# A change to a kernel

A Trainium2 kernel in raw Bass. Each change is traced through the code before it is run; then its result is given, and at the end why.

## The inputs

The reference program's inputs, by name, type and shape:

~~~text
x: float32 [8, 256, 512]
ctx_2048: float32 [8, 256, 512]
mask_BxS2_bk0: bool [8, 256]
L0_xattn_q_w: float32 [512, 512]
L0_xattn_q_b: float32 [512]
L0_xattn_k_w: float32 [512, 512]
L0_xattn_k_b: float32 [512]
L0_xattn_v_w: float32 [512, 512]
L0_xattn_v_b: float32 [512]
L0_xattn_k_img_w: float32 [512, 512]
L0_xattn_k_img_b: float32 [512]
L0_xattn_v_img_w: float32 [512, 512]
L0_xattn_v_img_b: float32 [512]
L0_xattn_o_w: float32 [512, 512]
L0_xattn_o_b: float32 [512]
L0_xattn_norm_q_w: float32 [512]
L0_xattn_norm_k_w: float32 [512]
L0_xattn_norm_k_img_w: float32 [512]
L0_ffn_gate_weight: float32 [64, 512]
L0_ffn_w_gate: float32 [64, 512, 192]
L0_ffn_w_up: float32 [64, 512, 192]
L0_ffn_w_down: float32 [64, 192, 512]
L1_ffn_gate_w: float32 [1408, 512]
L1_ffn_up_w: float32 [1408, 512]
L1_ffn_down_w: float32 [512, 1408]
L1_ffn_gate_s: float32 [1408]
L1_ffn_up_s: float32 [1408]
L1_ffn_down_s: float32 [512]
~~~

## The kernel

This version passes the check below. Parts that the changes do not touch are left out, as marked.

~~~python
from contextlib import ExitStack
import numpy as np
import concourse.bass as bass
from concourse import mybir
F32 = mybir.dt.float32
F32R = mybir.dt.float32r
F16 = mybir.dt.float16
I32 = mybir.dt.int32
U32 = mybir.dt.uint32
U8 = mybir.dt.uint8
ALU = mybir.AluOpType
ACT = mybir.ActivationFunctionType
AX = mybir.AxisListType
P = 128
B, S, D = 8, 256, 512
T = B * S
NT = T // P
TPB = S // P
# ... lines 19 to 21 left out
E, K, I = 64, 8, 192
NBLK = T * K // P + E
GB = 4
# ... lines 25 to 28 left out
F, FC = 1408, 1408 // P
# ... lines 30 to 32 left out
class Steps:
    def __init__(self, nc, ctx, name, names, lag=4):
        self.sem, self.names, self.lag, self.at = ctx.enter_context(nc.semaphore(name)), names, lag, 0
# ... lines 36 to 43 left out
    def wait(self, eng, unit, name):
        eng.wait_ge(self.sem, self.value(unit, name))
def apart(eng, sem):
    eng.sem_inc(sem, 1)
class Chain:
    def __init__(self, nc, ctx, name, eng=None):
        self.sem, self.n, self.eng = ctx.enter_context(nc.semaphore(name)), 0, eng
# ... lines 51 to 54 left out
def project(nc, x_in, xT_in, ctxT_in, wT_in, rows_in, X, qT, kT, V, ident, scratch, spare_row):
# ... lines 56 to 58 left out
    with ExitStack() as ctx:
        sb = lambda name, shape, dt=F32: ctx.enter_context(nc.sbuf_tensor(name, shape, dt))
        ps = lambda name, shape, dt=F32: ctx.enter_context(nc.psum_tensor(name, shape, dt))
        sem = lambda name: ctx.enter_context(nc.semaphore(name))
# ... lines 63 to 77 left out
        s_rows, s_o, s_id, s_mean_w, s_eps, s_apart = sem("p_rows"), sem("p_o"), sem("p_id"), sem("p_mean_w"), sem("p_eps"), sem("p_apart")
# ... lines 79 to 93 left out
        def _(eng):
# ... lines 95 to 117 left out
            eng.dma_start(three, rows_in[0:3, :].unsqueeze(0).to_broadcast([P, 3, D])).then_inc(s_rows, 16)
            context(1)
            eng.dma_start(two[:, :, :], rows_in[3:5, :].unsqueeze(0).to_broadcast([P, 2, D])).then_inc(s_rows, 16)
            tokens(0)
            residual(0)
            eng.dma_start(o_row, rows_in[5:6, :].to_broadcast([P, D])).then_inc(s_o, 16)
# ... lines 124 to 132 left out
        def _(eng):
# ... lines 134 to 142 left out
            eng.wait_ge(s_o, 16)
            for t in tiles:
# ... lines 145 to 148 left out
                eng.tensor_tensor(X[:, t, :], X[:, t, :], o_row, ALU.add)
        @block.tensor
        def _(eng):
            for x in (peK, peV, peQ, peKT, peQT):
                x.start(eng)
            def products(psum, high, low, w, first, ready):
                for c in range(DC):
                    if first:
# ... lines 157 to 279 left out
        def _(eng):
# ... lines 281 to 297 left out
            def k_bias(t):
                peK.wait(eng, t, "k")
                dveK.done(eng.tensor_tensor(pk[:, :], pk[:, :], k_row, ALU.add), "kb")
# ... lines 301 to 303 left out
            def v_bias(t):
                peV.wait(eng, t, "v")
                dveV.done(eng.tensor_tensor(V[:, t, :], pv[:, :], v_row, ALU.add), "vb")
            def q_scaled(t):
                peQ.wait(eng, t, "q")
                poolR.wait(eng, tile[t], "rstd")
                dveQ.done(eng.scalar_tensor_tensor(pq[t % 2][:, :], pq[t % 2][:, :], rstd[:, tile[t]:tile[t] + 1], q_row, ALU.mult, ALU.add), "qb")
# ... lines 311 to 316 left out
            def moments(t):
                eng.wait_ge(s_x[t // 4], 16)
                apart(eng, s_apart)
# ... lines 320 to 322 left out
                apart(eng, s_apart)
# ... lines 324 to 363 left out
    return [s_qw, s_mean, s_centred, s_high, s_low, s_mean_w, s_eps, s_id, s_o, s_rows] + [x.sem for x in (peK, peV, peQ, peKT, peQT, dveC, dveX, dveV, dveK, dveQ, dveS, actC, actX, actK, actQ, actKT, actQT, poolR)]
def attend(nc, a, used_up, qT, kT, V, Wraw, Wo, ident, y_dram, ffn_gu, ffn_d):
    GH, PAIR, UNITS = range(HG), 2, B * DC
# ... lines 367 to 370 left out
    with ExitStack() as ctx:
# ... lines 372 to 374 left out
        prob = sb("prob", [P, BUFS, PAIR, TPB, S])
        probT = sb("probT", [P, 2, HG, TPB, S])
        pS = [ps(f"pS{i}", [P, PAIR, TPB, S]) for i in range(2)]
        pT = [ps(f"pT{j}", [P, TPB, S]) for j in range(PAIR)]
        pO = [ps(f"pO{j}", [P, S]) for j in range(2)]
        peS, peO = Steps(nc, ctx, "a_peS", ["S"]), Steps(nc, ctx, "a_peO", ["O"])
# ... lines 381 to 391 left out
        def _(eng):
# ... lines 393 to 395 left out
            rest = y_dram.rearrange("(n p) d -> n p d", p=P)[T * K // P:NBLK]
            eng.wait_ge(s_zero, 1)
            for n in range(NBLK - T * K // P):
# ... lines 399 to 403 left out
            eng.wait_ge(s_rest, 16 * (NBLK - T * K // P))
# ... lines 405 to 411 left out
        def _(eng):
            for x in (peS, peT, peO):
                x.start(eng)
            def scores(s):
                u, x, b, g = place_of(s)
                actE.wait(eng, s - 2, "E")
                for h in range(TPB):
                    for i in range(PAIR):
                        rows = bass.ts(x * PAIR + i, HD)
                        m = eng.matmul(pS[s % 2][:, i, h, :], qT[rows, g, b * S + h * P:b * S + (h + 1) * P], kT[rows, g, bass.ts(b, S)],
                                       start=True, stop=True)
                peS.done(m, "S")
# ... lines 424 to 442 left out
            for s in slots:
                if s < SLOTS:
                    scores(s)
# ... lines 446 to 450 left out
        def _(eng):
            for x in (dveM, dveR, dveT):
                x.start(eng)
            for s in slots:
                if s < SLOTS:
                    peS.wait(eng, s, "S")
# ... lines 457 to 473 left out
        def _(eng):
            for x in (actE, actT, actO):
                x.start(eng)
            for s in slots:
# ... lines 478 to 495 left out
                if s % PAIRS == 0 and 0 <= s // PAIRS - 3 < UNITS:
                    u = s // PAIRS - 3
                    peO.wait(eng, u, "O")
                    actO.done(eng.activation(qT[:, u % DC, bass.ts(u // DC, S)], pO[u % 2][:, :], ACT.Copy), "O")
        @block.gpsimd
        def _(eng):
            poolN.start(eng)
            eng.memset(zero[:, :], 0.0).then_inc(s_zero, 1)
            for s in range(SLOTS):
                dveR.wait(eng, s, "R")
                for i in range(PAIR):
                    w = prob[:, s % BUFS, i, :, :]
                    poolN.done(eng.tensor_tensor(w, w, inv[:, s % BUFS, i, :].unsqueeze(2).to_broadcast([P, TPB, S]), ALU.mult), f"N{i}")
# ... lines 509 to 512 left out
def by_unit(eng, one, n, unroll, peel):
    assert (n - peel) % unroll == 0 and peel % unroll == 0
    with eng.Fori(0, (n - peel) // unroll) as i:
        for u in range(unroll):
            one(i * unroll + u, u, lambda k: True)
    for t in range(n - peel, n):
        one(t, t % unroll, lambda k, t=t: t + k < n)
def route(nc, a, h_dram, X, qT, Wo, L, mask16, cum16, m8, ident):
    tiles, HBUF = range(NT), 4
    THREE = ((0, 0), (0, 1), (1, 0))
    with ExitStack() as ctx:
        sb = lambda name, shape, dt=F32: ctx.enter_context(nc.sbuf_tensor(name, shape, dt))
        ps = lambda name, shape, dt=F32: ctx.enter_context(nc.psum_tensor(name, shape, dt))
        sem = lambda name: ctx.enter_context(nc.semaphore(name))
# ... lines 527 to 532 left out
        s_r, s_h, s_half, s_apart = sem("r_r"), [sem(f"r_h{i}") for i in range(HBUF)], sem("r_half"), sem("r_apart")
# ... lines 534 to 536 left out
        dveB = Steps(nc, ctx, "r_dveB", ["l", "top", "rest", "mask", "cum"])
# ... lines 538 to 618 left out
        def _(eng):
# ... lines 620 to 625 left out
            def residual(t):
                peO.wait(eng, t, "o")
                dveX.done(eng.tensor_tensor(X[:, t, :], po[t % 2][:, :], X[:, t, :], ALU.add), "x")
                dveX.wait(eng, t, "x")
                apart(eng, s_apart)
# ... lines 631 to 641 left out
            def best(t):
                dveB.wait(eng, t, "l")
                apart(eng, s_apart)
                dveB.done(eng.max(m8[:, t, :], L[:, t, :]), "top")
            def others(t):
                dveB.wait(eng, t, "top")
                apart(eng, s_apart)
                dveB.done(eng.match_replace(rest[:, :], m8[:, t, :], L[:, t, :], -3e38), "rest")
            def chosen(t):
                dveB.wait(eng, t, "rest")
                dveB.done(eng.tensor_tensor(mask16[:, t, :], L[:, t, :], rest[:, :], ALU.not_equal), "mask")
            def counted(t):
                dveB.wait(eng, t, "mask")
                if t == 0:
                    dveB.done(eng.tensor_copy(cum16[:, 0, :], mask16[:, 0, :]), "cum")
                else:
                    dveB.done(eng.tensor_tensor(cum16[:, t, :], cum16[:, t - 1, :], mask16[:, t, :], ALU.add), "cum")
# ... lines 659 to 674 left out
def place(nc, a, W, Wgu, ffn_gu, s_ffn, L, mask16, cum16, m8, slot8, w8, blk_tok, endb, blk_tab, tab_dram):
    ROUND = 1.5 * 2.0 ** 23
    with ExitStack() as ctx:
        sb = lambda name, shape, dt=F32: ctx.enter_context(nc.sbuf_tensor(name, shape, dt))
        ps = lambda name, shape, dt=F32: ctx.enter_context(nc.psum_tensor(name, shape, dt))
        sem = lambda name: ctx.enter_context(nc.semaphore(name))
        before, ones16 = sb("before", [P, P], F16), sb("ones16", [P, P], F16)
        nblk, one_e, end, first16 = sb("nblk", [P, E]), sb("one_e", [P, E]), sb("end", [P, E]), sb("first16", [P, E], F16)
        key, key8 = sb("key", [P, NT, E]), sb("key8", [P, NT, K])
        slot_f, blk_f, row_f, step = [sb(n, [P, NT, K]) for n in ("slot_f", "blk_f", "row_f", "step")]
        it_i, it_row, it_blk = sb("it_i", [P, NTAB + 1], I32), sb("it_row", [P, P], F16), sb("it_blk", [P, NTAB + 1], F16)
        tok_i, tok_half = sb("tok_i", [P, NT], I32), sb("tok_half", [P, NT])
        hotr, hotb = sb("hotr", [P, 2, K, P], F16), sb("hotb", [P, 2, K, NTAB + 1], F16)
        b_i, b_f, be, tab = sb("b_i", [P, 2], I32), sb("b_f", [P, 2, 2]), sb("be", [P, 2, 2]), sb("tab", [P, 2, 2], I32)
        new, le = sb("new", [P, 2]), sb("le", [P, 4, E])
        e8, total, winv = sb("e8", [P, NT, K]), sb("total", [P, NT]), sb("winv", [P, NT])
# ... lines 691 to 693 left out
        found = [sb(f"found{n}", [P, NT, K]) for n in range(2)]
# ... lines 695 to 700 left out
        s_tab, s_tab2, s_apart = sem("l_tab"), sem("l_tab2"), sem("l_apart")
# ... lines 702 to 704 left out
        def _(eng):
# ... lines 706 to 723 left out
            eng.tensor_tensor(marked[:, :, :], mask16[:, :, :], order[:, :].unsqueeze(1).to_broadcast([P, NT, E]), ALU.mult).then_inc(s_mark, 1)
        @block.tensor
        def _(eng):
# ... lines 727 to 734 left out
            for i in range(2):
                eng.matmul(prank[i][:, :], ones16[:, :], first16[:, :].unsqueeze(1).to_broadcast([P, 8, E]),
                           start=False, stop=True).then_inc(s_slot, 1)
            for t in range(NT):
                dveH.wait(eng, t, "hot")
                actH.wait(eng, t, "hot")
                for k in range(K):
                    m = eng.matmul(plist[:, :], hotr[:, t % 2, k, :], hotb[:, t % 2, k, :], start=t == 0 and k == 0, stop=t == NT - 1 and k == K - 1)
                peL.done(m, "list")
        @block.scalar
        def _(eng):
# ... lines 746 to 753 left out
            for t in range(NT):
                peL.wait(eng, t - 2, "list")
                for k in range(K - STEPS(t)):
# ... lines 757 to 772 left out
        def _(eng):
            dveH.start(eng)
            link = Chain(nc, ctx, "l_dvec", eng)
            eng.tensor_tensor(e8[:, :, :], m8[:, :, :], m8[:, :, 0:1].to_broadcast([P, NT, K]), ALU.subtract)
            eng.tensor_tensor(L[:, :, :], L[:, :, :], m8[:, :, 0:1].to_broadcast([P, NT, E]), ALU.subtract).then_inc(s_sub, 1)
# ... lines 778 to 780 left out
            link(eng.tensor_scalar(nblk[:, :], nblk[:, :], (P - 1) / 2, 1.0 / P, ALU.add, ALU.mult))
            link(eng.tensor_scalar(nblk[:, :], nblk[:, :], ROUND, -ROUND, ALU.add, ALU.add))
            link(eng.tensor_tensor_scan(end[:, :], one_e[:, :], nblk[:, :], 0.0, ALU.mult, ALU.add))
            eng.tensor_tensor(first16[:, :], end[:, :], nblk[:, :], ALU.subtract).then_inc(s_first, 1)
            eng.tensor_copy(endb[:, :], end[:, :])
            for i in range(2):
                eng.wait_ge(s_slot, i + 1)
                half = slice(i * 8, i * 8 + 8)
                link(eng.scalar_tensor_tensor(key[:, half, :], prank[i][:, :].rearrange("p (t e) -> p t e", e=E), SLOT_TOP, mask16[:, half, :], ALU.add, ALU.mult))
# ... lines 790 to 792 left out
            link(eng.tensor_scalar(slot_f[:, :, :], key8[:, :, :], -1.0, SLOT_TOP, ALU.mult, ALU.add))
            link(eng.tensor_scalar(blk_f[:, :, :], slot_f[:, :, :], -(P - 1) / 2, 1.0 / P, ALU.add, ALU.mult))
            link(eng.tensor_scalar(blk_f[:, :, :], blk_f[:, :, :], ROUND, -ROUND, ALU.add, ALU.add))
            eng.tensor_scalar(step[:, :, :], blk_f[:, :, :], -1.0, -0.5, ALU.mult, ALU.add).then_inc(s_step, 1)
            link(eng.scalar_tensor_tensor(row_f[:, :, :], blk_f[:, :, :], -float(P), slot_f[:, :, :], ALU.mult, ALU.add))
            eng.wait_ge(s_iota, 1)
            link(eng.tensor_tensor(le[:, :, :], end[:, :].unsqueeze(1).to_broadcast([P, 4, E]),
                                   b_f[:, :, :].rearrange("p i v -> p (i v)").unsqueeze(2).to_broadcast([P, 4, E]), ALU.is_le))
# ... lines 801 to 816 left out
            def with_experts():
                eng.wait_ge(s_mark, 1)
                link(eng.tensor_tensor(both[:, :, :], part[:, :, :], marked[:, :, :], ALU.add))
# ... lines 820 to 831 left out
            def weighted():
                link(eng.tensor_tensor(bits[0][:, :, :], bits[0][:, :, :], bits[1][:, :, :], ALU.bitwise_or))
                link(eng.tensor_tensor(w8[:, :, :], bits[0][:, :, :].bitcast(F32), winv[:, :].unsqueeze(2).to_broadcast([P, NT, K]), ALU.mult))
            for t in range(NT):
                peL.wait(eng, t - 2, "list")
                for k in range(K):
                    eng.tensor_scalar(hotr[:, t % 2, k, :], it_row[:, :], row_f[:, t, k:k + 1], tok_half[:, t:t + 1], ALU.is_equal, ALU.mult)
                for k in range(K - STEPS(t), K):
# ... lines 840 to 861 left out
class ExpertWeights:
    def __init__(self, nc, ctx, both, a):
        sb = lambda name, shape, dt=F32: ctx.enter_context(nc.sbuf_tensor(name, shape, dt))
        sem = lambda name: both.enter_context(nc.semaphore(name))
# ... lines 866 to 894 left out
    def raw_free(self, eng, n, s_apart):
        for low in (self.s_low_gu, self.s_low_d):
            eng.wait_ge(low, n + 1)
            apart(eng, s_apart)
    def ready_d(self, eng, n):
        eng.wait_ge(self.s_low_d, n + 1)
def used_groups(eng, endb):
    end = eng.value_load(endb[0:1, E - 1:E], min_val=T * K // P, max_val=NBLK)
    return eng.snap((end + GB - 1) // GB, min_val=T * K // P // GB, max_val=NBLK // GB)
def each_group(eng, begin, groups, one):
    least, four = T * K // P // GB, 4
    if begin < least:
        with eng.Fori(begin, least) as i:
            one(i)
    with eng.Fori(0, (NBLK // GB - least) // four) as n:
        first = eng.snap(n * four + least, min_val=least, max_val=NBLK // GB - four)
        with eng.If(first < groups):
            with eng.Fori(0, four) as j:
                i = eng.snap(first + j, min_val=least, max_val=NBLK // GB - 1)
                with eng.If(i < groups):
                    one(i)
# ... lines 916 to 918 left out
    eng.wait_ge(s_root, 1)
    link(eng.reciprocal(lnp[:, :, 0], lnp[:, :, 0]))
    link(eng.scalar_tensor_tensor(lnp[:, :, 1], mv[:, :, 0], -1.0, lnp[:, :, 0], ALU.mult, ALU.mult))
def experts(nc, block, ctx, h_dram, y_dram, W, Wgu, ffn_d, X, slot8, w8, spares, low_bits, s_ffn, s_over, blk_tok, endb, blk_tab, ident):
    with ExitStack() as held_here:
        sb = lambda name, shape, dt=F32: held_here.enter_context(nc.sbuf_tensor(name, shape, dt))
        ps = lambda name, shape, dt=F32: held_here.enter_context(nc.psum_tensor(name, shape, dt))
        sem = lambda name: ctx.enter_context(nc.semaphore(name))
        idx = [sb(f"idx{n}", [P, GB], U32) for n in range(2)]
        identr, s_identr = sb("identr", [P, P], F32R), sem("m_identr")
        hidTl = sb("hidTl", [P, 2, P], F32R)
        xg, xT = sb("xg", [P, GB, D], F32R), [sb(f"bxT{h}", [P, 2, DC, P], F32R) for h in "hl"]
        act_g, hid, hidTm, y = sb("act_g", [P, 2, I]), sb("hid", [P, 2, I]), sb("hidTm", [P, 2, 2, P], F32R), sb("y", [P, 2, D])
        px, pg, ph, py = [[ps(f"m_{n}{i}", [P, D]) for i in range(2)] for n in ("x", "g", "h", "y")]
        s_g, s_apart = [sem(f"m_g{u}") for u in range(GB)], sem("m_apart")
        s_y, s_clear = [sem(f"m_y{u}") for u in range(2)], sem("m_clear")
        held = spares[:, :, :].rearrange("p i (n d) -> p (i n) d", d=D)
        rounds = [range(WORDS * r, min(WORDS * (r + 1), FC)) for r in range(len(WORDS_AT))]
        s_words, dveD = [sem(f"m_words{r}") for r in range(len(rounds))], Steps(nc, ctx, "m_dveD", ["words"])
        peX, peG = Steps(nc, ctx, "m_peX", ["xT"]), Steps(nc, ctx, "m_peG", ["g"])
        peH, peY = Steps(nc, ctx, "m_peH", ["hT"]), Steps(nc, ctx, "m_peY", ["y"])
        dveX, dveH, dveT = Steps(nc, ctx, "m_dveX", ["xTl"]), Steps(nc, ctx, "m_dveH", ["h"]), Steps(nc, ctx, "m_dveT", ["hTc", "hTl"])
        actX, actS = Steps(nc, ctx, "m_actX", ["xTh"]), Steps(nc, ctx, "m_actS", ["silu"])
        actT, actY = Steps(nc, ctx, "m_actT", ["hTh"]), Steps(nc, ctx, "m_actY", ["y"])
# ... lines 943 to 949 stand in the diff
        def entry(eng, b):
            e = eng.value_load(blk_tab[0:1, bass.ds((b + 2) * 2, 1)], min_val=0, max_val=E - 1)
            return e, eng.snap(e % NWB, min_val=0, max_val=NWB - 1)
        def begun(eng, b, most=E - NWB):
            return eng.value_load(blk_tab[0:1, bass.ds((b + 2) * 2 + 1, 1)], min_val=0, max_val=most)
        def split_next(eng, e, first, part):
            with eng.If(e > 0):
                n = e + (NWB - 1)
                peY.wait(eng, first - 1, "y")
                part(eng, n, n % NWB)
        @block.sync
        def _(eng):
            def one(b, u):
                e = begun(eng, b)
                actY.wait(eng, b, "y")
                eng.dma_start(y_dram[bass.ts(b, P), :], y[:, u % 2, :]).then_inc(s_y[u % 2], 16)
                with eng.If(e > 0):
                    with eng.If(e < E - NWB):
                        W.landed(eng, W.s_landing[NWB], e + 1)
                        with eng.If(e < E - NWB - 1):
                            W.raw_free(eng, e + 1, s_apart)
                            W.load(eng, begun(eng, b, E - NWB - 2) + (NWB + 1), (e + 1) % NWB, W.s_landing[NWB])
            def stores(i):
                for u in range(GB):
                    one(i * GB + u, u)
# ... lines 975 to 978 left out
            W.raw_free(eng, 0, s_apart)
            W.load(eng, NWB, 0, W.s_landing[NWB])
            W.landed(eng, W.s_landing[NWB], 1)
            W.raw_free(eng, 1, s_apart)
# ... lines 983 to 999 left out
        def _(eng):
# ... lines 1001 to 1003 left out
            def gather(i, u, half):
# ... lines 1005 to 1007 left out
                apart(eng, s_apart)
# ... lines 1009 to 1016 left out
            ends = [eng.value_load(endb[0:1, E - K + k:E - K + k + 1], min_val=E - K + k + 1, max_val=NBLK) for k in early]
# ... lines 1018 to 1022 left out
            least, four = T * K // P // GB, 4
# ... lines 1024 to 1026 left out
            with eng.Fori(0, (NBLK // GB - least) // four) as n:
                first = eng.snap(n * four + least, min_val=least, max_val=NBLK // GB - four)
                with eng.If(first < groups):
                    with eng.Fori(0, four // 2) as j:
                        for half in range(2):
                            i = eng.snap(first + j * 2 + half, min_val=least, max_val=NBLK // GB - 1)
# ... lines 1033 to 1036 left out
            for k in early:
                eng.wait_ge(s_y[0], (ends[k] + 1) // 2 * 16 + 16)
                eng.wait_ge(s_y[1], ends[k] // 2 * 16 + 16)
                apart(eng, s_apart)
                for i in firsts:
                    n = k * TPB + i
                    if n >= AHEAD:
                        eng.wait_ge(s_early[n % AHEAD], n // AHEAD * 16)
# ... lines 1045 to 1047 left out
                    apart(eng, s_apart)
                    eng.indirect_dma_start(raw_rows[n % len(raw_rows)], None, y_dram, bass.IndirectOffsetOnAxis(ap=slot8[:, i, k:k + 1], axis=0)).then_inc(s_early[n % AHEAD], 16)
# ... lines 1050 to 1052 left out
        def _(eng):
# ... lines 1054 to 1095 left out
            def one(i, u, before, following):
                b = i * GB + u
                needed = needs(b + 1, following[0])
                turn(b + 2, (u + 2) % GB, i + 1 + (u + 2) // GB)
                gate_up(b + 1, (u + 1) % GB, *following, needed)
                after = entry(eng, b + 2)
                turn_hidden(b, u)
                if before is not None:
                    down(b - 1, (u - 1) % GB, *before)
                return after
            kept = [(eng.alloc_register(f"m_e{n}"), eng.alloc_register(f"m_buf{n}")) for n in range(3)]
            def group(i, before, this, following):
                for u in range(GB):
                    after = one(i, u, before, following)
# ... lines 1110 to 1118 left out
            down(eng.snap(used * GB - 1, min_val=T * K // P - 1, max_val=NBLK - 1), GB - 1, *taken()[0])
        @block.vector
        def _(eng):
# ... lines 1122 to 1156 left out
            def one(b, u, before, first):
                turned(b + 2, u + 2)
                if first and u == 0:
                    W.low_gu(eng, 2, 2)
                e = begun(eng, b - 1)
                split_next(eng, before, b - 2, W.low_d)
                split_next(eng, e, b - 1, W.low_gu)
                hidden(b + 1, u + 1)
                lows(b, u)
                if first and u == 0:
                    W.low_d(eng, 2, 2)
                return e
            def blocks(i, first):
                before = begun(eng, i * GB - 2)
                for u in range(GB):
                    before = one(i * GB + u, u, before, first)
# ... lines 1173 to 1199 left out
            for k in early:
                for i in firsts:
                    n = k * TPB + i
                    eng.wait_ge(s_early[n % AHEAD], (n // AHEAD + 1) * 16)
                    if k > 0:
                        dveE.wait(eng, 0, f"k{k - 1}_{i}")
                    dveE.done(eng.scalar_tensor_tensor(X[:, i, :], raw_rows[n % len(raw_rows)], w8[:, i, k:k + 1], X[:, i, :], ALU.mult, ALU.add), f"k{k}_{i}")
        @block.scalar
        def _(eng):
# ... lines 1209 to 1228 left out
            def one(i, u, before, first):
                b = i * GB + u
                turned(b + 2, u + 2)
                if first and u == 0:
                    W.high_gu(eng, 2, 2)
                    W.high_d(eng, 2, 2)
                e = begun(eng, b - 1)
                split_next(eng, before, b - 2, W.high_d)
                split_next(eng, e, b - 1, W.high_gu)
                silu(b + 1, u + 1)
                highs(b, u)
                if not (first and u == 0):
                    out(b - 1, (u - 1) % GB, None if first and u < 3 else i * 32 + (u + 1) // 2 * 16)
                return e
# ... lines 1243 to 1248 left out
            def group(i, first):
                before = begun(eng, i * GB - 2)
                for u in range(GB):
                    before = one(i, u, before, first)
            group(0, True)
            each_group(eng, 1, used, lambda i: group(i, False))
            last = eng.snap(used * GB - 1, min_val=T * K // P - 1, max_val=NBLK - 1)
            out(last, GB - 1, eng.snap(used * 32, min_val=T * K // P * 8, max_val=NBLK * 8))
        return dveE
def finish(nc, block, ctx, a, out, y_dram, X, spares, spare, slot8, w8, Wgu, ffn_d, low_bits, s_ffn, s_over, added, ident):
    TI, fs, GUB = range(TPB), range(FC), 3
    downs = [(i, f) for i in TI for f in fs]
    TURN_AT = FC + 5
    ADDS = {0: 2, 1: 3, 2: 2, 3: 1, 4: 1, 8: 1}
    GATHERS = {1: 1, 2: 2, 3: 1, 4: 1, 5: 1, 6: 1, 7: 1}
    GATHERS_2, GATHERS_3 = {0: 2, 1: 2, 2: 2, 3: 1}, {4: 1, 5: 1, 6: 1, 7: 1, 8: 1, 9: 1, 10: 2}
    with ExitStack() as held_here:
        sb = lambda name, shape, dt=F32: held_here.enter_context(nc.sbuf_tensor(name, shape, dt))
        ps = lambda name, shape, dt=F32: held_here.enter_context(nc.psum_tensor(name, shape, dt))
        sem = lambda name: ctx.enter_context(nc.semaphore(name))
        Wdn = sb("ffn_d", [P, FC, D], F32R)
        hT = [sb(f"hT_{h}", [P, FC, S], F32R) for h in ("high", "low")]
        G = sb("G", [P, TPB, K, D])
        memT, mem = sb("memT_sb", [P, DC, S]), sb("mem_sb", [P, TPB, D])
        open8, neg, valid = sb("mask_b", [P, B, S], U8), sb("neg", [P, S]), sb("valid", [P, B])
        stats, mv, lnp = sb("n_stats", [P, TPB, 6]), sb("n_mv", [P, TPB, 2]), sb("n_lnp", [P, TPB, 2])
        stats4, mv4, lnp4 = sb("n_stats4", [P, TPB, 6]), sb("n_mv4", [P, TPB, 2]), sb("n_lnp4", [P, TPB, 2])
        xn = spare[0].rearrange("p (i d) -> p i d", i=TPB)
        x3T = spare[1].rearrange("p (i c n) -> p i c n", i=TPB, c=DC)
        x4T = [sb(f"x4T_{h}", [P, DC, S], F32R) for h in ("high", "low")]
        score, nmax, tot, inv = sb("score", [P, TPB, S]), sb("nmax", [P, TPB, 2]), sb("mtot", [P, TPB]), sb("minv", [P, TPB])
        pr, prT = sb("mp", [P, TPB, S]), sb("mpT", [P, TPB, TPB, P])
        gs, us, ds_ = sb("gate_s", [P, FC]), sb("up_s", [P, FC]), sb("down_s", [P, D])
        gl, hid, o = sb("gl", [P, 2, S]), sb("f_hid", [P, 2, S]), sb("f_o", [P, TPB, D])
        ones, minus_half = sb("f_ones", [P, 1]), sb("minus_half", [P, TPB])
        odd_f, odd, exact = sb("odd_f", [P, D]), sb("odd", [P, 1]), sb("exact", [1, 1], I32)
        px, py = [[ps(f"f_{n}{i}", [P, D]) for i in range(2)] for n in ("x", "y")]
        pgu, psc = [ps(f"f_g{i}", [P, D]) for i in range(GUB)], ps("f_sc", [P, TPB, S])
        ppT = px[0][:, :].rearrange("p (i n) -> p i n", i=TPB)
        s_g, s_m, s_s, s_apart = [[sem(f"f_g{i}_{k}") for k in range(K)] for i in TI], sem("f_m"), sem("f_s"), sem("f_apart")
        s_mem, s_o = sem("f_mem"), [sem(f"f_o{i}") for i in TI]
        s_odd, s_sum, s_exact = sem("f_odd"), sem("f_sum"), sem("f_exact")
        each = lambda *names: [f"{n}{i}" for n in names for i in TI]
        poolH = Steps(nc, ctx, "f_poolH", [f"l{f}" for f in fs])
        poolR, poolR4 = Steps(nc, ctx, "f_poolR", ["eps", "rstd"]), Steps(nc, ctx, "f_poolR4", ["eps4", "rstd4"])
        peC = Steps(nc, ctx, "f_peC", each("x3T", "s", "pT", "r", "x4T"))
        peG, peY = Steps(nc, ctx, "f_peG", [f"g{f}" for f in fs]), Steps(nc, ctx, "f_peY", each("y"))
        dveA = Steps(nc, ctx, "f_dveA", [f"k{k}_{i}" for k in range(K) for i in TI] + each("st", "mv") + ["shift"])
        dveC = Steps(nc, ctx, "f_dveC", ["neg"] + each("sc", "max", "nmax", "inv", "invv", "x", "st4", "mv4") + ["shift4"] + each("x4Tl"))
        dveH = Steps(nc, ctx, "f_dveH", [f"h{f}" for f in fs])
        dveY = Steps(nc, ctx, "f_dveY", [n for i in TI for n in (f"s{i}", f"o{i}")])
# ... lines 1300 to 1306 stand in the diff
            one(B - 1, False, False)
        @block.sync
# ... lines 1309 to 1319 stand in the diff
            added.wait(eng, 0, f"k{K - 1}_{TPB - 1}")
# ... lines 1321 to 1330 stand in the diff
                    eng.dma_start(out[bass.ts(b * TPB + i, P), :], o[:, i, :]).then_inc(s_o[i], 16)
            by_batch(eng, one)
            for s in s_o:
                eng.wait_ge(s, 16 * (B + 1))
        @block.gpsimd
        def _(eng):
            for x in (poolH, poolR, poolR4):
                x.start(eng)
            places = [(i, k) for k in range(K) for i in TI]
            def gather(b, which):
                for i, k in which:
                    if b > 1:
                        dveA.wait(eng, b - 1, f"k{k}_{i}")
                        apart(eng, s_apart)
                    t = b * TPB + i
                    eng.indirect_dma_start(G[:, i, k, :], None, y_dram,
                                           bass.IndirectOffsetOnAxis(ap=slot8[:, t, k:k + 1], axis=0)).then_inc(s_g[i][k], 16)
            def low(b, f):
                actH.wait(eng, b, f"h{f}")
                poolH.done(eng.tensor_tensor(hT[1][:, f, :], hid[:, f % 2, :], hT[0][:, f, :].bitcast(F32), ALU.subtract), f"l{f}")
            def deviations(b, step, written, tag, m, ln):
                written.wait(eng, b, f"mv{tag}{TPB - 1}")
                apart(eng, s_apart)
                step.done(eng.tensor_scalar_add(ln[:, :, 0], m[:, :, 1], LN_EPS), "eps" + tag)
                step.wait(eng, b, "eps" + tag)
                step.done(eng.tensor_tensor(ln[:, :, 0], ln[:, :, 0], minus_half[:, :], ALU.pow), "rstd" + tag)
            def deviations_a(b):
                deviations(b, poolR, dveA, "", mv, lnp)
            def deviations_4(b):
                deviations(b, poolR4, dveC, "4", mv4, lnp4)
            eng.wait_ge(s_over, 1)
            Chain(nc, ctx, "f_poolc", eng)(eng.memset(minus_half[:, :], -0.5))
            gather(1, places[:3])
            deviations_a(0)
            gather(1, places[3:])
            gather(2, places[:4])
            deviations_4(0)
            gather(2, places[4:9])
            deviations_a(1)
            for b in range(B):
                n, of_2, beside = 0, 9, GATHERS if b > 0 else GATHERS_3
                for f in fs:
                    low(b, f)
# ... lines 1374 to 1380 stand in the diff
                        n += beside.get(f, 0)
                if b < B - 3:
                    gather(b + 3, places[n:n + 4])
                if b < B - 2:
                    deviations_a(b + 2)
                if b < B - 3:
                    gather(b + 3, places[n + 4:])
        @block.tensor
        def _(eng):
            for x in (peC, peG, peY):
                x.start(eng)
            def turn(b, step, ready):
                for i in TI:
                    actC.wait(eng, b, f"{ready}{i}")
                    if step == "x3T":
                        dveC.wait(eng, b - 1, f"x4Tl{i}")
                    else:
                        dveC.wait(eng, b, f"x{i}")
# ... lines 1399 to 1406 stand in the diff
                    for c in range(DC):
                        m = eng.matmul(psc[:, i, :], x3T[:, i, c, :], memT[:, c, :], start=c == 0, stop=c == DC - 1)
                    peC.done(m, f"s{i}")
            def turn_probs(b):
                for i in TI:
                    actC.wait(eng, b, f"e{i}")
                    for kt in range(TPB):
                        m = eng.transpose(ppT[:, i, bass.ts(kt, P)], pr[:, i, bass.ts(kt, P)], ident[:, :])
# ... lines 1415 to 1427 stand in the diff
            read(0)
            eng.wait_ge(s_exact, 1)
            apart(eng, s_apart)
            all_exact = eng.value_load(exact[0:1, 0:1], min_val=0, max_val=1)
            turn(0, "x4T", "n4_")
            def gate_up(b, more, way, late):
                beside = {1: lambda: turn(b + 1, "x3T", "n"), 2: lambda: scores(b + 1), 4: lambda: turn_probs(b + 1), 6: lambda: read(b + 1)}
                for f in fs:
                    if more and f - late in beside:
                        beside[f - late]()
                    if f < GUB:
                        dveH.wait(eng, b - 1, f"h{[x for x in fs if x % GUB == f][-1]}")
                    else:
                        dveH.wait(eng, b, f"h{f - GUB}")
                    for n in range(2):
                        for c in range(DC):
                            for part, x in enumerate(x4T):
                                m = eng.matmul(pgu[f % GUB][:, bass.ts(n, S)], Wgu[:, n, c, bass.ts(f, P)].bitcast(way), x[:, c, :].bitcast(way),
                                               start=c == 0 and part == 0, stop=c == DC - 1 and part == 1)
                    peG.done(m, f"g{f}")
            def down(b, more, way):
                eng.wait_ge(s_ffn, 32)
                for at, (i, f) in enumerate(downs):
                    if more and at == TURN_AT:
                        turn(b + 1, "x4T", "n4_")
                    if f == 0:
                        dveY.wait(eng, b - 1, f"s{i}")
                    if i == 0:
                        poolH.wait(eng, b, f"l{f}")
                    for part, h in enumerate(hT):
                        m = eng.matmul(py[i][:, :], h[:, f, bass.ts(i, P)].bitcast(way), Wdn[:, f, :].bitcast(way),
                                       start=f == 0 and part == 0, stop=f == FC - 1 and part == 1)
                    if f == FC - 1:
                        peY.done(m, f"y{i}")
            def one(b, more, way, late=0):
                dveC.wait(eng, b, f"x4Tl{TPB - 1}")
                apart(eng, s_apart)
# ... lines 1465 to 1471 stand in the diff
            at = [x.at for x in (peC, peG, peY)]
            with eng.If(all_exact > 0):
                batches(F32R)
            for x, n in zip((peC, peG, peY), at):
                x.at = n
            with eng.If(all_exact < 1):
                batches(F32)
        @block.vector
        def _(eng):
            for x in (dveA, dveC, dveH, dveY):
                x.start(eng)
            link = Chain(nc, ctx, "f_link", eng)
            eng.wait_ge(s_over, 1)
            link(eng.memset(ones[:, :], 1.0))
            def add_expert(b, i, k):
                t = b * TPB + i
                if k > 0:
                    dveA.wait(eng, b, f"k{k - 1}_{i}")
                eng.wait_ge(s_g[i][k], b * 16)
                dveA.done(eng.scalar_tensor_tensor(X[:, t, :], G[:, i, k, :], w8[:, t, k:k + 1], X[:, t, :], ALU.mult, ALU.add), f"k{k}_{i}")
            def moments(b, step, tag, last, written, st, m):
                for i in TI:
                    if last:
                        written.wait(eng, b, last.format(i))
                    apart(eng, s_apart)
                    step.done(eng.bn_stats(st[:, i, :], X[:, b * TPB + i, :]), f"st{tag}{i}")
                for i in TI:
                    step.wait(eng, b, f"st{tag}{i}")
                    apart(eng, s_apart)
# ... lines 1501 to 1504 left out
            def moments_a(b):
                moments(b, dveA, "", f"k{K - 1}_{{}}", dveA, stats, mv)
            def scales_a(b):
                scales(b, dveA, poolR, "", mv, lnp)
            def negatives(b):
                dveC.wait(eng, b - 1, f"sc{TPB - 1}")
                dveC.done(eng.tensor_scalar(neg[:, :], open8[:, b, :], 1.0, 1e30, ALU.subtract, ALU.mult), "neg")
            def maxima(b):
                dveC.wait(eng, b, "neg")
                peC.wait(eng, b, f"s{TPB - 1}")
                for i in TI:
                    actC.wait(eng, b - 1, f"e{i}")
                    dveC.done(eng.scalar_tensor_tensor(score[:, i, :], psc[:, i, :], D ** -0.5, neg[:, :], ALU.mult, ALU.add), f"sc{i}")
                for i in TI:
                    dveC.wait(eng, b, f"sc{i}")
                    dveC.done(eng.tensor_reduce(nmax[:, i, 0:1], score[:, i, :], axis=AX.X, op=ALU.max), f"max{i}")
                for i in TI:
                    dveC.wait(eng, b, f"max{i}")
                    dveC.done(eng.tensor_scalar_mul(nmax[:, i, 1:2], nmax[:, i, 0:1], -1.0), f"nmax{i}")
            def inverses(b):
                for i in TI:
                    actC.wait(eng, b, f"e{i}")
                    dveC.done(eng.reciprocal(inv[:, i:i + 1], tot[:, i:i + 1]), f"inv{i}")
                for i in TI:
                    dveC.wait(eng, b, f"inv{i}")
                    dveC.done(eng.tensor_tensor(inv[:, i:i + 1], inv[:, i:i + 1], valid[:, bass.ds(b, 1)], ALU.mult), f"invv{i}")
            def add_read(b):
                for i in TI:
# ... lines 1533 to 1535 left out
                    dveC.done(eng.scalar_tensor_tensor(X[:, t, :], px[i][:, :], inv[:, i:i + 1], X[:, t, :], ALU.mult, ALU.add), f"x{i}")
# ... lines 1537 to 1543 left out
            def low(b):
                for i in TI:
# ... lines 1546 to 1549 left out
            def store(b, i):
                peY.wait(eng, b, f"y{i}")
                eng.wait_ge(s_o[i], (b + 1) * 16)
                dveY.done(eng.tensor_tensor(o[:, i, :], py[i][:, :], ds_[:, :], ALU.mult), f"s{i}")
                dveY.wait(eng, b, f"s{i}")
                dveY.done(eng.tensor_tensor(o[:, i, :], o[:, i, :], X[:, b * TPB + i, :], ALU.add), f"o{i}")
            def find_odd():
                link(eng.tensor_scalar(low_bits[:, :], low_bits[:, :], LOW_BITS, None, ALU.bitwise_and))
                link(eng.tensor_copy(odd_f[:, :], low_bits[:, :]))
                link(eng.tensor_reduce(odd[:, :], odd_f[:, :], axis=AX.X, op=ALU.max))
                eng.sem_inc(s_odd, 1)
            def find_exact():
                eng.wait_ge(s_sum, 1)
                link(eng.tensor_scalar(exact[:, :], py[0][0:1, 0:1], 0.0, None, ALU.is_equal))
                eng.sem_inc(s_exact, 1)
            adds = [(i, k) for k in range(K) for i in TI]
            def add(b, which):
                for i, k in which:
                    add_expert(b, i, k)
            for i in TI:
                added.wait(eng, 0, f"k{K - 1}_{i}")
            eng.sem_inc(dveA.sem, TPB * K)
            dveA.at = TPB * K
            moments_a(0)
            scales_a(0)
            eng.wait_ge(s_m, 16)
# ... lines 1576 to 1591 stand in the diff
            def one(b, more, more2, late=0):
                beside = {0: negatives, 1: maxima, 5: read_in, 6: moments_4, 8: scales_4}
                n = 0
                for f in fs:
                    actG.wait(eng, b, f"g{f}")
                    if f < 2:
                        poolH.wait(eng, b - 1, f"l{FC - 2 + (f + 1) % 2}")
                    else:
                        poolH.wait(eng, b, f"l{f - 2}")
                    dveH.done(eng.scalar_tensor_tensor(hid[:, f % 2, :], pgu[f % GUB][:, S:2 * S], us[:, f:f + 1], gl[:, f % 2, :],
                                                       ALU.mult, ALU.mult), f"h{f}")
                    if more and f - late in beside:
                        beside[f - late](b + 1)
                    if more2:
                        add(b + 2, adds[n:n + ADDS.get(f, 0)])
                        n += ADDS.get(f, 0)
                if more2:
                    add(b + 2, adds[n:])
                    moments_a(b + 2)
                store(b, 0)
                if more:
                    low(b + 1)
                if more2:
                    scales_a(b + 2)
                store(b, 1)
            by_batch(eng, one)
        @block.scalar
        def _(eng):
# ... lines 1620 to 1622 left out
            def norm(b, written, tag, ln, step):
                written.wait(eng, b, "shift" + tag)
                for i in TI:
# ... lines 1626 to 1629 left out
                    apart(eng, s_apart)
# ... lines 1631 to 1633 left out
            def turned_3(b):
                for i in TI:
# ... lines 1636 to 1638 left out
            def exps(b):
                for i in TI:
# ... lines 1641 to 1644 left out
            def turned_probs(b):
                peC.wait(eng, b, f"pT{TPB - 1}")
                for i in TI:
# ... lines 1648 to 1651 left out
            def high_4(b):
                for i in TI:
# ... lines 1654 to 1661 left out
            def one(b, more, more2, late=0):
                beside = {0: turned_3, 1: exps, 3: turned_probs}
                for f in fs:
                    peG.wait(eng, b, f"g{f}")
                    if f < 2:
                        dveH.wait(eng, b - 1, f"h{FC - 2 + f}")
                    else:
                        dveH.wait(eng, b, f"h{f - 2}")
                    actG.done(eng.activation(gl[:, f % 2, :], pgu[f % GUB][:, 0:S], ACT.Silu, scale=gs[:, f:f + 1]), f"g{f}")
                    if f > 0:
                        high(b, f - 1)
                    if late and f == 0:
                        norm_3(1)
                    if more and f - late in beside:
                        beside[f - late](b + 1)
                high(b, FC - 1)
                if more:
                    norm_4(b + 1)
                    high_4(b + 1)
                if more2:
                    norm_3(b + 2)
            by_batch(eng, one)
def build(nc, a, out):
    h_dram = nc.dram_tensor("h_rows", (T, D), F32).ap()
    y_dram = nc.dram_tensor("y_rows", (NBLK * P, D), F32).ap()
    tab_dram = nc.dram_tensor("block_table", (NTAB, 2), I32).ap()
    ffn_gu, ffn_d = nc.dram_tensor("ffn_gu_words", (P, 2 * DC * F), F32).ap(), nc.dram_tensor("ffn_d_words", (P, FC * D), F32).ap()
    with ExitStack() as ctx:
        sb = lambda name, shape, dt=F32, ctx=ctx: ctx.enter_context(nc.sbuf_tensor(name, shape, dt))
        X, ident = sb("X", [P, NT, D]), sb("ident", [P, P])
        slot8, w8 = sb("slot8", [P, NT, K], U32), sb("w8", [P, NT, K])
# ... lines 1693 to 1698 left out
        m8 = low_bits[:, 0:NT * K].bitcast(F32).rearrange("p (t k) -> p t k", t=NT)
        with ExitStack() as first:
            qT, kT, V = sb("qT", [P, DC, T], ctx=first), sb("kT", [P, DC, T], ctx=first), sb("V", [P, NT, D], ctx=first)
            used_up = project(nc, a["x"], a["xT"], a["ctxT"], a["attn_wT"], a["rows"], X, qT, kT, V, ident, spares, low_bits[:, :].bitcast(F32))
            Wraw, Wo = sb("wo_raw", [P, DC, D], ctx=first), [sb(f"wo_{h}", [P, DC, D], F32R, ctx=first) for h in ("high", "low")]
# ... lines 1704 to 1706 left out
        s_ffn = ctx.enter_context(nc.semaphore("s_ffn"))
        both = ctx.enter_context(ExitStack())
        s_over = ctx.enter_context(nc.semaphore("s_over"))
        with ExitStack() as moe:
            W = ExpertWeights(nc, moe, both, a)
            place(nc, a, W, Wgu, ffn_gu, s_ffn, L, mask16, cum16, m8, slot8, w8, blk_tok, endb, blk_tab, tab_dram)
            block = both.enter_context(nc.Block())
            added = experts(nc, block, both, h_dram, y_dram, W, Wgu, ffn_d, X, slot8, w8, spares, low_bits, s_ffn, s_over, blk_tok, endb, blk_tab, ident)
        finish(nc, block, both, a, out, y_dram, X, spares, spare, slot8, w8, Wgu, ffn_d, low_bits, s_ffn, s_over, added, ident)
def lay_out(i):
# ... lines 1717 to 1719 left out
    mem = f["ctx_2048"].reshape(B, S, DC, P)
    down = f["L0_ffn_w_down"]
    gu = np.concatenate([f["L0_ffn_w_gate"], f["L0_ffn_w_up"]], axis=2)
    return {
# ... lines 1724 to 1731 left out
        "memT": np.ascontiguousarray(mem.transpose(3, 0, 2, 1)),
        "mem": chunks(f["ctx_2048"].reshape(T, D)),
        "mask": f["mask_BxS2_bk0"],
# ... lines 1735 to 1741 left out
def kernel(**inputs):
# ... lines 1743 to 1750 left out
    return got.results[0]["out"].reshape(B, S, D)
~~~

## The check

Each version is built for the chip and then run in the instruction-level simulator with its race detector on. The run must end, and the outputs must be finite and agree with the reference within bounds. A version can fail by a data race, a semaphore race, a deadlock, NaN or inf, wrong values, a read of memory that it has not written, or a refusal by the build. The simulator fills memory that was never written with NaN and refuses most reads of bytes that still belong to an earlier tile. The race detector takes semaphore waits and drains, with what follows from them, as order. Queue order serves between TensorE's matmuls and transposes, except in the row-tile case below; on another engine it does not order a compute instruction's write after an earlier compute instruction's read, whatever the distance. It also counts as data races, when nothing orders them, two engines on one PSUM bank and 32-partition quadrant, reads included; two matmuls from different row tiles of one tiling mode into one bank and quadrant; and two Pool instructions in which different Q7 cores both read or both write the same 16 partitions, the cores being counted from each operand's start partition. A wait on an engine's compute instruction covers its earlier compute instructions. Most reads of SBUF or PSUM bytes last written under another tensor's name are refused, padding included.

## Change 1, to the kernel above

~~~diff
--- before.py
+++ after.py
@@ -943,7 +943,7 @@
         poolI = Steps(nc, ctx, "m_poolI", ["idx"])
         firsts, early = range(TPB), range(K)
         raw_rows = [W.raw_gu[:, :, :].rearrange("p c f -> p (c f)")[:, bass.ts(n, D)] for n in range(NWB * DC * 2 * I // D)] + [W.raw_d[:, n, :] for n in range(NWB * 2)]
-        AHEAD = 3
+        AHEAD = 4
         s_early, dveE = [sem(f"m_early{n}") for n in range(AHEAD)], Steps(nc, ctx, "m_dveE", [f"k{k}_{i}" for k in early for i in firsts])
         dveB = Steps(nc, ctx, "m_dveB", ["bits"])
         THREE = ((0, 0), (0, 1), (1, 0))
@@ -1300,7 +1300,7 @@
         actC = Steps(nc, ctx, "f_actC", each("n", "x3T", "e", "pT") + each("n4_", "x4Th"))
         actG, actH = Steps(nc, ctx, "f_actG", [f"g{f}" for f in fs]), Steps(nc, ctx, "f_actH", [f"h{f}" for f in fs])
         def by_batch(eng, one):
-            one(0, True, True, 1)
+            one(0, True, True, 2)
             with eng.Fori(1, B - 2) as b:
                 one(b, True, True)
             one(B - 2, True, False)
@@ -1309,11 +1309,15 @@
         def _(eng):
             for s in s_o:
                 eng.sem_inc(s, 16)
+            def load_T(b):
+                eng.dma_start(memT[:, :, :], a["memT"][:, b, :, :]).then_inc(s_mem, 16)
             def load(b):
-                eng.dma_start(memT[:, :, :], a["memT"][:, b, :, :]).then_inc(s_mem, 16)
                 eng.dma_start(mem[:, :, :], a["mem"][:, bass.ts(b, TPB), :]).then_inc(s_mem, 16)
+            load_T(0)
+            eng.dma_start(open8[:, :, :], a["mask"].unsqueeze(0).to_broadcast([P, B, S])).then_inc(s_m, 16)
+            added.wait(eng, 0, f"k{K - 2}_{TPB - 1}")
+            apart(eng, s_apart)
             load(0)
-            eng.dma_start(open8[:, :, :], a["mask"].unsqueeze(0).to_broadcast([P, B, S])).then_inc(s_m, 16)
             eng.dma_start(gs[:, :], a["gate_s"]).then_inc(s_s, 16)
             eng.dma_start(us[:, :], a["up_s"]).then_inc(s_s, 16)
             eng.dma_start(ds_[:, :], a["down_s"].unsqueeze(0).to_broadcast([P, D])).then_inc(s_s, 16)
@@ -1321,10 +1325,12 @@
             apart(eng, s_apart)
             eng.dma_start(Wdn[:, :, :].rearrange("p f d -> p (f d)").bitcast(F32), ffn_d).then_inc(s_ffn, 16)
             peC.wait(eng, 0, f"r{TPB - 1}")
+            load_T(1)
             load(1)
             def one(b, more, more2, late=0):
                 if more2:
                     peC.wait(eng, b + 1, f"r{TPB - 1}")
+                    load_T(b + 2)
                     load(b + 2)
                 for i in TI:
                     dveY.wait(eng, b, f"o{i}")
@@ -1374,7 +1380,7 @@
                     if b == 0:
                         gather(2, places[of_2:of_2 + GATHERS_2.get(f, 0)])
                         of_2 += GATHERS_2.get(f, 0)
-                    if b < B - 1 and f == 7 + (b == 0):
+                    if b < B - 1 and f == 7 + 2 * (b == 0):
                         deviations_4(b + 1)
                     if b < B - 3:
                         gather(b + 3, places[n:n + beside.get(f, 0)])
@@ -1399,8 +1405,8 @@
                     for c in range(DC):
                         m = eng.transpose(px[i][:, bass.ts(c, P)], xn[:, i, bass.ts(c, P)], ident[:, :])
                     peC.done(m, f"{step}{i}")
-            def scores(b):
-                eng.wait_ge(s_mem, (b + 1) * 32)
+            def scores(b, first=None):
+                eng.wait_ge(s_mem, first or (b + 1) * 32)
                 for i in TI:
                     actC.wait(eng, b, f"x3T{i}")
                     dveC.wait(eng, b - 1, f"sc{TPB - 1}")
@@ -1415,13 +1421,14 @@
                     peC.done(m, f"pT{i}")
             def read(b):
                 actC.wait(eng, b, f"pT{TPB - 1}")
+                eng.wait_ge(s_mem, (b + 1) * 32)
                 for i in TI:
                     for kt in range(TPB):
                         m = eng.matmul(px[i][:, :], prT[:, i, kt, :], mem[:, kt, :], start=kt == 0, stop=kt == TPB - 1)
                     peC.done(m, f"r{i}")
             eng.wait_ge(s_over, 1)
             turn(0, "x3T", "n")
-            scores(0)
+            scores(0, 16)
             eng.wait_ge(s_odd, 1)
             eng.matmul(py[0][0:1, 0:1], odd[:, :], ones[:, :], start=True, stop=True).then_inc(s_sum, 1)
             turn_probs(0)
@@ -1465,7 +1472,7 @@
                 gate_up(b, more, way, late)
                 down(b, more, way)
             def batches(way):
-                one(0, True, way, 1)
+                one(0, True, way, 2)
                 with eng.Fori(1, B - 1) as b:
                     one(b, True, way)
                 one(B - 1, False, way)
@@ -1576,16 +1583,16 @@
             link(eng.tensor_reduce(valid[:, :], open8[:, :, :], axis=AX.X, op=ALU.max))
             negatives(0)
             find_odd()
-            add(1, adds[:5])
+            add(1, adds[:2])
             maxima(0)
             find_exact()
-            add(1, adds[5:12])
+            add(1, adds[2:9])
             read_in(0)
             moments_4(0)
             scales_4(0)
-            add(1, adds[12:14])
+            add(1, adds[9:12])
             low(0)
-            add(1, adds[14:])
+            add(1, adds[12:])
             moments_a(1)
             scales_a(1)
             eng.wait_ge(s_s, 48)
~~~

### Trace

1. The hunks, in order.
- H1: `AHEAD` goes from 3 to 4. It touches semaphores `m_early0..3` and the `n % AHEAD` and `n // AHEAD` counts.
- H2: `by_batch` passes `late=2` for batch 0.
- H3: on sync, `load` splits into `load_T` (`memT`) and `load` (`mem`), both incrementing `s_mem`. `load(0)` moves after the mask DMA and a wait on `k6_1`.
- H4: `load_T(1)` and `load_T(b + 2)` are added before the matching `load`.
- H5: Pool's `deviations_4(1)` moves from f=8 to f=9 in batch 0.
- H6: `scores(b, first=None)` waits `first or (b + 1) * 32`.
- H7: `read` gains `wait_ge(s_mem, (b + 1) * 32)`, and `scores(0, 16)` is called.
- H8: TensorE batch 0 passes `late=2`.
- H9: DVE splits the batch 1 adds at 2, 9 and 12.

2. H1: there are K*TPB = 16 gathers, n = 0..15. Gather 4 waits `s_early[0]` >= 16, which gather 0 supplies. Gather 9 waits `s_early[1]` >= 32 (gathers 1 and 5). Gather 15 waits `s_early[3]` >= 48 (3, 7, 11). DVE waits `(n // AHEAD + 1) * 16`: n=0 waits 16 and n=15 waits 64. Each semaphore has one gather in flight, so these waits have a single meaning. The row index `n % len(raw_rows)` does not depend on AHEAD. The guard for a row's reuse is in lines 1045 to 1047, left out. The hunk costs one more semaphore. The printed experts and finish parts hold well under a hundred, against the 256 on the core, of which some are reserved.

3. H2 and H8: does the shift form a cycle? In batch 0, PE runs x3T(1) before g3, scores before g4, turn_probs before g6 and read before g8. ACT runs turned_3 after g2, exps after g3 and turned_probs after g5. DVE runs negatives after h2, maxima after h3, read_in after h7, moments_4 after h8 and scales_4 after h10. PE's scores before g4 needs ACT's turned_3 after its g2, which needs PE's x3T before g3; that in turn needs no later ACT step. DVE's maxima after h3 needs scores, and PE reaches those once h0 has freed g3's bank. ACT's exps need maxima, which need only ACT g3. PE's turn_probs before g6 needs exps. DVE's read_in after h7 needs `r`, and PE issues that before g8 after g7, which waited only on h4. FC is 11, so the last key, 8+2=10, still lies in `fs`. No cycle appears in these lines.

4. H5: Pool at f=9 runs `low(0, 9)` and then waits `mv4` of unit 1, which DVE makes after h8. `low(0, 9)` waits ACT h9, issued after ACT g10. ACT g10 needs PE g10, which needs DVE h7. DVE h10 needs Pool l8, issued before. DVE's scales_4 after h10 needs Pool's rstd4, placed at f=9 and not behind l10. This closes.

5. H9: the slices are 2 + 7 + 3 + 4 = 16, so every add occurs once and in order. Pool's `gather(2, places[:4])` stands before `deviations_4(0)` and waits adds 0..3 of batch 1. DVE has issued 9 adds before `moments_4(0)`. `gather(2, places[4:9])` waits up to add 8, which is the ninth and is also issued by then. The remaining batch 2 gathers come after all 16. No deadlock follows.

6. H4: `load_T(1)` overwrites `memT` after `peC` r1 of unit 0. Scores(0) are earlier on PE and a completed `r1` covers them. In the loop, `r1` of b+1 precedes both loads for b+2. Two DMAs per batch give 32 increments each. Scores(1) waits 64, the sum of all four DMAs issued so far. The next pair is issued only after read(1), so 64 can be met only by all four. The last trip is the same: scores(7) waits 256, the total of 16 DMAs.

7. H3 with H6 and H7: which increments can meet `scores(0, 16)`? Sync issues `load_T(0)` with +16 on `s_mem`, then the mask on `s_m`. It then runs `added.wait(eng, 0, f"k{K - 2}_{TPB - 1}")` and `load(0)` with +16 on the same `s_mem`. No sync wait on `s_mem` stands between them. `added` is `dveE`, incremented by `scalar_tensor_tensor` on gathered expert rows; those instructions do not wait for `memT`. So its k6_1 tick says nothing about `load_T(0)` having landed.

8. Could TensorE reach the wait only while `load(0)` is still unissued? `turn(0, "x3T", "n")` waits ACT `n`, which follows the batch 0 moments. Before these, DVE has `added.wait(eng, 0, f"k{K - 1}_{i}")`, that is k7_0 and k7_1. `load(0)` needs only k6_1, which is earlier. So both DMAs can be in flight, or `load(0)` complete, when PE waits for 16. The reverse order is open too: nothing holds `load(0)` back until PE has passed.

9. Does one issuing queue order the two completions? The Trainium skill, in "DMA: Bandwidth & Descriptors", says completion is not FIFO per issuing engine. It says two DMAs in flight sharing a semaphore let a later one's early increments fill an earlier one's count. Here 16 can come from `load(0)` alone or from a mixture, while part of `memT` has not landed. `psc` matmuls then read `memT[:, c, :]` early. The old threshold of 32 required both DMAs; 16 does not identify one.

10. Might another wait ahead of scores(0) cover `load_T(0)`? The mask is on `s_m`, a separate DMA that TensorE does not wait for. `s_over` precedes it, and DVE's `s_m` wait comes only after `scales_a(0)`, behind the shift that ACT `n` waits for. Sync's printed lines never wait on `s_mem`. `read(0)` waits 32 correctly, but it comes after scores(0). The few sync lines between the loads are all in the diff, so no unseen wait stands there.

11. H3's `mem` bytes: `load(0)` formerly ran with no k6 wait and now runs later, so its write only gains order. `read` has the matching 32 wait.

12. Ranking: the arithmetic and the late shifts hold. The ambiguous 16 on `s_mem` is structural and present on every schedule: a wait that two unordered increments can meet. The unordered read of `memT` is its consequence, so a semaphore race is the expected first report. The remaining doubt is whether the detector treats two DMAs on one sync queue as ordered.

Verdict before the run: it fails with a semaphore race (chance of passing: 20 in 100).

### Result

The version failed with a semaphore race.

~~~text
SemaphoreRace: PE (I-16836) waits for semaphore $255 f_mem >= 16, which can be met by SP (I-15937) (incremented it to 16) and also by SP (I-15941) (incremented it to 32): on hardware the wait may pass after either.
~~~

## Trying a fix

Steps 7 to 9 found this: the wait for 16 is `scores(0, 16)`; I-15937 and I-15941 are `load_T(0)` and `load(0)`, counting 16 and 32. The second increment must be ordered after the first, so sync has to wait between them.

~~~diff
--- before.py
+++ after.py
@@ -1318,4 +1318,5 @@
             added.wait(eng, 0, f"k{K - 2}_{TPB - 1}")
             apart(eng, s_apart)
+            eng.wait_ge(s_mem, 16)
             load(0)
             eng.dma_start(gs[:, :], a["gate_s"]).then_inc(s_s, 16)
~~~

Sync's wait can be met only by `load_T(0)`, so `load(0)` follows the increments that TensorE's 16 counts. Later waits count both DMAs of a batch, and no semaphore is added. The wait needs only a DMA already issued, so it closes no cycle. The remaining risk is a hidden second fault: the gather rows' overlap with `mem` rests on left-out lines. That weighs lightly. Chance of passing: 85 in 100.

The patched version passed the check.

The run confirms that `load(0)` ordered behind `load_T(0)` satisfies the detector; the patched version was not run on a chip. The patch cures the fault and gives up the overlap of these two loads; the rest of the change stays. The cause's "must be ordered after the first, so sync has to wait between them" is too strong: a wait for 32 in `scores(0)`, a semaphore of its own for one load, or issuing `load(0)` after TensorE's wait has passed would also do. The forecast's overlap of gather rows with `mem` was a guess at left-out lines.

## Why change 1 failed

The deciding rule is the Trainium skill's, in "DMA: Bandwidth & Descriptors": two DMAs in flight on one semaphore can fill each other's count. Before the change `scores` waited `(b + 1) * 32`, the sum of both loads. A chip could be harmed: eight engines finishing both loads give 16 while the other eight still owe `memT` bytes. That was not run, and `load_T(0)` may well have landed before `load(0)` is issued.

The trace in hindsight. The forecast of a semaphore race was right. Step 7 decided it by finding no sync wait on `s_mem` between the two increments, with step 8 for the timing and step 9 for the rule.

Step 3 is false where it says maxima "need only ACT g3": `maxima` also runs `peC.wait(eng, b, f"s{TPB - 1}")`, and DVE's h3 waits `poolH` l1. The absence of a cycle still holds. Step 9 is too strong in "from `load(0)` alone": both loads spread over the same sixteen engines, and each engine's increment lands only after its earlier writes, so on a chip an early 16 can come only from a mixture.

Recounts that hold: 2 + 7 + 3 + 4 = 16 adds, and 16 DMAs give 256.

The message settles step 12's doubt: the increments of these two DMAs from one issuing queue are not taken as ordered. Step 2 left the reuse of a raw row to unprinted lines. The patched version keeps `AHEAD = 4` and the shifted work, and it passed with them.

To carry over. When a load is split or one of two DMAs sharing a semaphore is delayed, check every wait for less than their combined total. A threshold that names only the first DMA needs its own semaphore, or the second DMA must be issued after the first has landed or after that wait has passed.
